# A change to a kernel

A Trainium2 kernel in raw Bass. Each change is traced through the code before it is run; then its result is given, and at the end why.

## The inputs

From the reference program:

~~~python
kernel_name = 'mk_macaron_d2_jaxref_r8_028f56'
~~~

The reference program's inputs, by name, type and shape:

~~~text
L0_attn_hidden_states: float32 [4, 512, 256]
L0_attn_W_in: float32 [256, 4640]
L0_attn_b_in: float32 [4640]
L0_attn_conv_w: float32 [2560, 4]
L0_attn_conv_b: float32 [2560]
L0_attn_A_log: float32 [32]
L0_attn_D_param: float32 [32]
L0_attn_dt_bias: float32 [32]
L0_attn_norm_w: float32 [2048]
L0_attn_W_out: float32 [2048, 256]
L0_attn_b_out: float32 [256]
L0_attn_mup_vector: float32 [4640]
L0_ffn_w_gate: float32 [256, 8]
L0_ffn_w1: float32 [8, 256, 512]
L0_ffn_w3: float32 [8, 256, 512]
L0_ffn_w2: float32 [8, 512, 256]
L1_attn_key: float32 [2, 256, 256]
L1_attn_value: float32 [2, 256, 256]
L1_attn_Wqkv: float32 [768, 256]
L1_attn_Wproj: float32 [256, 256]
L1_attn_bproj: float32 [256]
L1_ffn_gate_w: float32 [256, 32]
L1_ffn_wg: float32 [32, 256, 96]
L1_ffn_wu: float32 [32, 256, 96]
L1_ffn_wd: float32 [32, 96, 256]
L1_ffn_sg: float32 [256, 192]
L1_ffn_su: float32 [256, 192]
L1_ffn_sd: float32 [192, 256]
~~~

## The kernel

This version passes the check below. Parts that the changes do not touch are left out, as marked.

~~~python
import concourse.bass as bass
from concourse import mybir
from contextlib import ExitStack
F32 = mybir.dt.float32
F32R = mybir.dt.float32r
BF16 = mybir.dt.bfloat16
ALU = mybir.AluOpType
ACT = mybir.ActivationFunctionType
AX = mybir.AxisListType.X
P = 128
B, L, D = 4, 512, 256
T = B * L
NT = T // P
KD = D // P
# ... lines 15 to 40 left out
def wait_apart(eng, sem, value, passed):
    eng.wait_ge(sem, value)
    eng.sem_inc(passed, 1)
def product(nc, out, lhs, rhs, start, stop, **kw):
    for n, (a, b) in enumerate(PASSES):
        last = nc.tensor.matmul(out, lhs[a], rhs[b], start=start and n == 0, stop=stop and n == len(PASSES) - 1, **kw)
    return last
# ... lines 48 to 106 left out
class Norm(Part):
# ... lines 108 to 115 left out
        self.psT = [s.ps(f"T{j}") for j in range(4)]
# ... lines 117 to 126 left out
    def vector(self, dve):
        nc, x, xT = self.nc, self.M["x"], self.M["xT"]
# ... lines 129 to 155 left out
    def scalar(self, act):
        nc, x, xT = self.nc, self.M["x"], self.M["xT"]
# ... lines 158 to 173 left out
    def tensor(self, pe):
        for t in range(NT):
            pe.wait_ge(self.s_xn, t + 1)
            if t >= 4:
                pe.wait_ge(self.s_lo, t - 3)
# ... lines 179 to 182 left out
class Logits(Part):
    def __init__(self, nc, M, s, norm, w_dram, E, squash, out):
# ... lines 185 to 190 left out
        self.s_w, self.s_whi, self.s_wlo, self.s_lT, self.s_out, self.s_tok, self.s_cap = (
            s.sem("l_" + n) for n in ("w", "w_hi", "w_lo", "product", "copied", "token_major", "tanh"))
    def sync(self, sp):
        sp.dma_start(self.w[:, :, :], self.w_dram.rearrange("(k p) e -> p k e", p=P)).then_inc(self.s_w, 16)
    def gpsimd(self, pool):
        nc, zero = self.nc, self.M["zero"]
        pool.wait_ge(self.s_w, 16)
        nc.gpsimd.tensor_tensor(self.wr[0][:, :, :], self.w[:, :, :],
                                zero[:, :].unsqueeze(2).to_broadcast([P, KD, self.E]), ALU.add).then_inc(self.s_whi, 1)
# ... lines 200 to 202 left out
    def tensor(self, pe):
        nc, E, xT, norm = self.nc, self.E, self.M["xT"], self.norm
        pe.wait_ge(self.s_wlo, 1)
        for b in range(T // 512):
            pe.wait_ge(norm.s_lo, 4 * b + 4)
# ... lines 208 to 288 left out
class Spread(Part):
# ... lines 290 to 293 left out
    def tensor(self, pe):
        E = self.of.E
# ... lines 296 to 305 left out
class FFN(Part):
# ... lines 307 to 310 left out
        self.NC = NC = len(self.sizes)
        self.two = two = 2 if groups > 1 else 1
        self.rounds = groups // two
        self.steps = [(slot, b, c) for slot in range(two) for b in range(self.NB) for c in range(NC)]
        self.N = len(self.steps)
# ... lines 316 to 333 left out
        self.psO = s.ps("O", (P, 1024))
# ... lines 335 to 340 left out
    def prepare(self, pool, i, j):
        nc, raw, wts = self.nc, self.raw, self.wts
        pool.wait_ge(self.s_raw[j], i * self.LOADED + self.LOADED)
        for n, at in self.full(j):
# ... lines 345 to 348 left out
            nc.gpsimd.tensor_tensor(hi, raw[j][n][at], zero.to_broadcast(hi.shape), ALU.add).then_inc(self.s_whi, 1)
# ... lines 350 to 368 left out
    def scalar(self, act):
        nc, sg, hf, hr, psG, N = self.nc, self.sg, self.hf, self.hr, self.psG, self.N
        two, rounds = self.two, self.rounds
        steps, sizes = self.steps, self.sizes
# ... lines 373 to 383 left out
    def tensor(self, pe):
        nc, wts, hr, psG, psU, psO = self.nc, self.wts, self.hr, self.psG, self.psU, self.psO
        psC, NW = self.psC, self.NW
        NC, NB, N, two, rounds, steps = self.NC, self.NB, self.N, self.two, self.rounds, self.steps
        sizes, lanes = self.sizes, self.lanes
        NF = self.NF
        xT = self.M["xT"]
        def up(i, n):
            slot, b, c = steps[n % N]
            k, j = sizes[c], n % 2
            toks = slice(b * 512, (b + 1) * 512)
            if b == 0 and c == 0:
                pe.wait_ge(self.s_wlo, i * (NW * two) + NW * (n // N * two + slot + 1))
# ... lines 397 to 408 left out
        def down(i, n):
            slot, b, c = steps[n]
            k, j = sizes[c], n % 2
            pe.wait_ge(self.s_hlo, i * N + (n + 1))
            for t in range(4):
                if c == 0 and t % 2 == 0:
                    pe.wait_ge(self.s_out, i * (2 * two * NB) + (2 * (slot * NB + b) + t // 2 + 1))
# ... lines 416 to 430 left out
    def vector(self, dve):
        nc, sg, hf, hr, psU, psO, psC, N = self.nc, self.sg, self.hf, self.hr, self.psU, self.psO, self.psC, self.N
        two, rounds, steps, sizes, groups, weight = self.two, self.rounds, self.steps, self.sizes, self.groups, self.weight
        lanes = self.lanes
        x = self.M["x"]
        def read_out(i, n):
            slot, b, c = steps[n]
            dve.wait_ge(self.s_down, i * N + (n + N + 1))
            if weight is None:
                for u in range(2):
                    cols = slice((b * 4 + 2 * u) * D, (b * 4 + 2 * u + 2) * D)
                    nc.vector.scalar_tensor_tensor(x[:, cols], psO[:, 2 * u * D:2 * (u + 1) * D], 0.5, x[:, cols],
                                                   ALU.mult, ALU.add).then_inc(self.s_out, 1)
                return
            for t in range(4):
                cols = slice((b * 4 + t) * D, (b * 4 + t + 1) * D)
                last = nc.vector.scalar_tensor_tensor(
# ... lines 448 to 494 left out
        "xT": [sb(f"xT_{q}", [P, KD, T], F32R) for q in ("hi", "lo")],
        "ident": sb("ident", [P, P]),
        "zero": sb("zero", [P, 1]),
        "ident16": sb("ident16", [P, P], BF16),
        "sel": sb("sel", [96, 32 * 96], BF16),
# ... lines 500 to 509 left out
def ffn0(nc, M, name, gate, w1, w3, w2, x_loaded=None):
    E = w1.shape[0]
# ... lines 512 to 526 left out
def ffn1(nc, M, name, gate, wg, wu, wd, sg, su, sd):
    E, F = wg.shape[0], wg.shape[2]
# ... lines 529 to 558 left out
def attention(nc, M, name, w_qkv, w_proj, b_proj):
    HEADS, HD = 16, 16
    PAIRS = HEADS // 2
    TB = L // P
    xT, x, ident = M["xT"], M["x"], M["ident"]
    with Stage(nc, name) as keep:
# ... lines 565 to 569 left out
        with Stage(nc, name + "w") as s:
# ... lines 571 to 576 left out
            s_tw, s_tp, s_hi, s_lo, s_v, s_vout, s_mask, s_bias = (
                s.sem(n) for n in ("tw", "tp", "hi", "lo", "v", "v_out", "mask", "bias"))
            def loads(sp):
                sp.dma_start(wn[:, :, :], w_qkv.rearrange("(r p) n -> p r n", p=P)).then_inc(s_w, 16)
                sp.dma_start(pn[:, :, :], w_proj.rearrange("(r p) n -> p r n", p=P)).then_inc(s_p, 16)
                sp.dma_start(bias[:, :], b_proj.rearrange("(a n) -> a n", a=1).to_broadcast([P, D])).then_inc(s_b, 16)
# ... lines 583 to 599 left out
            def _(pe):
# ... lines 601 to 612 left out
                pe.wait_ge(s_lo, KD)
# ... lines 614 to 643 left out
            def _(dve):
                n = [0]
                ones = ident[:, :].rearrange("p (h r) -> p h r", h=2)
# ... lines 647 to 660 left out
                for k in range(KD):
                    dve.wait_ge(s_hi, k + 1)
                    nc.vector.tensor_tensor(values(wv[1], k), columns(k, 2), values(wv[0], k), ALU.subtract)
                    for w, c in ((wq, 0), (wk, 1)):
                        for dst, hi in zip(blocks(w[1], k), blocks(w[0], k)):
                            last = nc.vector.tensor_tensor(dst, columns(k, c), hi, ALU.subtract)
                    last.then_inc(s_lo, 1)
                dve.wait_ge(s_hi, KD + 1)
                nc.vector.tensor_tensor(wp[1][:, :, :].rearrange("p m n -> p (m n)"), psP[:, :],
                                        wp[0][:, :, :].rearrange("p m n -> p (m n)"), ALU.subtract).then_inc(s_lo, 1)
        RING, LAG = 4, 3
        with Stage(nc, name + "m") as s:
# ... lines 673 to 687 left out
            psS = [s.ps(f"S{j}") for j in range(2)]
            psT = [s.ps(f"T{j}") for j in range(2)]
            psC = [s.ps(f"C{j}") for j in range(2)]
            (s_zero, s_vb, s_q, s_k, s_qh, s_kh, s_qs, s_ks, s_sc, s_mx, s_mc, s_mt, s_q2, s_st, s_exp, s_pv, s_cu, s_rc,
             s_ctx, s_chi, s_clo, s_o, s_x) = (s.sem(n) for n in (
                 "zero", "vb", "q", "k", "qh", "kh", "qs", "ks", "score", "max", "maxcols", "maxT", "q2", "scoreT",
                 "exp", "pv", "raw_ctx", "recip", "ctx", "ctx_hi", "ctx_lo", "o", "x"))
            s_chain, s_pool_passed, s_vhi, s_plo = (s.sem(n) for n in ("chain", "pool_passed", "v_hi", "probs_lo"))
            UN = 8
            NU = PAIRS * UN
# ... lines 698 to 717 left out
            def _(pool):
                def fill(b, n, count, after=None):
# ... lines 720 to 723 left out
                    if after is not None:
                        wait_apart(pool, s_pv, after, s_pool_passed)
                    nc.gpsimd.tensor_tensor(vb[:, :, at, 0:HD], v_pair, zero, ALU.add).then_inc(s_vhi, 1)
                    wait_apart(pool, s_vhi, count, s_pool_passed)
                    nc.gpsimd.tensor_tensor(vb[:, :, at, HD:2 * HD], v_pair, vb[:, :, at, 0:HD], ALU.subtract)\
                        .then_inc(s_vb, 1)
                def step(b, n):
                    for u in range(UN):
                        if there(b, n + 1):
                            pool.wait_ge(s_exp, b * NU + ((n + 1) * UN + u + 3))
# ... lines 734 to 744 left out
            def _(pe):
                def project(b, n, w, first, last):
                    if first == 0:
                        pe.wait_ge(s_qs if w is wq else s_ks, b * PAIRS + (n + 1))
                        if w is wq and n - 4 in ROUND:
                            pe.wait_ge(s_x, b * PAIRS + (n - 6))
                        if w is wk and n >= 2:
                            pe.wait_ge(s_q2, b * PAIRS + n)
                    toks = bass.ds(b * L + n // PAIRS * L, L)
                    at = n % PAIRS
                    for p in range(first, last + 1):
                        k, (i, j) = p // 3, PASSES[p % 3]
                        done = nc.tensor.matmul((psQ if w is wq else psK)[:, :], w[i][:, k, 2 * at:2 * at + 2, :, :].rearrange("p h a d -> p (h a d)"),
                                                xT[j][:, k, toks], start=p == 0, stop=p == 5)
                    if last == 5:
                        done.then_inc(s_q if w is wq else s_k, 1)
                def score(b, n, u):
# ... lines 762 to 766 left out
                    pe.wait_ge(s_mx, b * NU + (n * UN + u + 1))
                    nc.tensor.matmul(psS[u % 2][:, :], qs[j][rows, t * P:(t + 1) * P], ks[j][rows, :],
                                     start=True, stop=True).then_inc(s_sc, 1)
                def maxima(b, n):
# ... lines 771 to 777 left out
                    last.then_inc(s_mt, 1)
                def scoreT(b, n, u):
# ... lines 780 to 783 left out
                    pe.wait_ge(s_exp, b * NU + (n * UN + u + 1))
                    nc.tensor.matmul(psT[u % 2][:, :], ks[n % 4][rows, t * P:(t + 1) * P], q2[n % 2][rows, :],
                                     start=True, stop=True).then_inc(s_st, 1)
                def values(b, n, u):
# ... lines 788 to 790 left out
                    pe.wait_ge(s_plo, b * NU + (n * UN + u + 1))
# ... lines 792 to 798 left out
                def output(b, n, tile):
                    m, u = (n - 3) // 2, (n - 3) % 2
                    if tile == 0:
                        pe.wait_ge(s_clo, b * CHUNKS + (m + 1))
                        pe.wait_ge(s_x, b * PAIRS + (n - 2))
                        if there(b, n + 4):
                            pe.wait_ge(s_qs, b * PAIRS + (n + 6))
                    t = 2 * u + tile
                    last = product(nc, psQ[:, tile * D:(tile + 1) * D], [a[:, t * P:(t + 1) * P] for a in cr[m % 2]],
                                   [a[:, bass.ds(b, 1), :].rearrange("p a n -> p (a n)") for a in wp], True, True)
                    if tile == 1:
                        last.then_inc(s_o, 1)
# ... lines 811 to 829 left out
                pe.sem_inc(s_o, 4)
                whole(pe, step)
            @block.scalar
            def _(act):
                def exp(b, n, u):
                    act.wait_ge(s_st, b * NU + (n * UN + u + 1))
                    j = u % RING
                    nc.scalar.activation(pT[j][:, :], psT[u % 2][:, :], ACT.Exp, scale=HD ** -0.5)
                    nc.scalar.activation(pr[j][0][:, :], psT[u % 2][:, :], ACT.Exp, scale=HD ** -0.5).then_inc(s_exp, 1)
# ... lines 839 to 852 left out
                def context_hi(b, m):
                    act.wait_ge(s_ctx, b * CHUNKS + (m + 3))
                    act.wait_ge(s_o, b * PAIRS + (2 * m + 2))
# ... lines 856 to 872 left out
            def _(dve):
                def row_max(b, n, u):
                    dve.wait_ge(s_sc, b * NU + (n * UN + u + 1))
                    nc.vector.tensor_reduce(mx[n % 2][:, u:u + 1], psS[u % 2][:, :], AX, ALU.max).then_inc(s_mx, 1)
                def max_columns(b, n):
                    dve.wait_ge(s_mx, b * NU + (n * UN + UN + 2))
# ... lines 879 to 885 left out
                def shift(b, n):
                    dve.wait_ge(s_mt, b * PAIRS + (n + 1))
                    nc.vector.tensor_tensor(q2[n % 2][:, :], psK[:, :], qs[n % 4][:, :], ALU.add).then_inc(s_q2, 1)
                def stack_q(b, n):
                    dve.wait_ge(s_qh, b * PAIRS + (n + 1))
                    nc.vector.scalar_tensor_tensor(qs[n % 4][:, :], qh[:, :], neg_q[:, 0:1], psQ[:, :],
                                                   ALU.mult, ALU.add).then_inc(s_qs, 1)
                def stack_k(b, n):
                    dve.wait_ge(s_kh, b * PAIRS + (n + 1))
                    nc.vector.scalar_tensor_tensor(ks[n % 4][:, :], kh[:, :], neg_k[:, 0:1], psK[:, :],
                                                   ALU.mult, ALU.add).then_inc(s_ks, 1)
# ... lines 897 to 908 left out
                def output(b, n):
                    m, u = (n - 3) // 2, (n - 3) % 2
                    dve.wait_ge(s_o, b * PAIRS + (n + 2))
                    cols = slice((m * TB + 2 * u) * D, (m * TB + 2 * u + 2) * D)
                    nc.vector.tensor_tensor(x[:, cols], psQ[:, :], x[:, cols], ALU.add).then_inc(s_x, 1)
# ... lines 914 to 941 left out
                dve.sem_inc(s_x, 1)
                whole(dve, step)
def mamba(nc, M, name, w_in, b_in, conv_w, conv_b, a_log, d_param, dt_bias, norm_w, w_out, b_out, mup):
    H, PD, G, S, KW = 32, 64, 8, 32, 4
    DS = H * PD
    GF = DS // G
    HG = H // G
    GK = GF // P
    OX, OB, OC, ODT = DS, 2 * DS, 2 * DS + G * S, 2 * DS + 2 * G * S
    W = NT * H
    x, xT, ident = M["x"], M["xT"], M["ident"]
    with Stage(nc, name) as keep:
# ... lines 954 to 956 left out
        aT = keep.sb("decay_parts", [3 * H, T], BF16)
        sel = keep.sb("select_head", [3 * H, H * P], BF16)
# ... lines 959 to 963 left out
        dsk = keep.sb("d_skip", [P, H])
# ... lines 965 to 967 left out
        with Stage(nc, name + "d") as s:
# ... lines 969 to 978 left out
            s_tr, s_ev, s_aT, s_cp, s_cpt, s_cps, s_tot, s_xb = (
                s.sem(n) for n in ("tr", "ev", "aT", "cp", "cpT", "cps", "tot", "xb"))
            def loads(sp):
# ... lines 982 to 984 left out
                with nc.allow_non_contiguous_dma(reason="parameters of one word a partition"):
                    for src, off, dst in ((conv_b, 0, cbx), (mup, OX, mux), (b_in, OX, bix), (norm_w, 0, nw)):
                        sp.dma_start(dst[:, 0:G * GK], src[off:off + DS].rearrange("(c p) -> p c", p=P)).then_inc(s_par, 16)
                    for src, off, dst in ((conv_b, DS, cbb), (mup, OB, mub), (b_in, OB, bib)):
                        for h in range(2):
                            sp.dma_start(dst[h * S:(h + 1) * S, 0:G], src[off + h * G * S:off + (h + 1) * G * S]
                                         .rearrange("(g s) -> s g", s=S)).then_inc(s_par, 16)
                sp.dma_start(cwx[:, 0:G * GK, :], conv_w[0:DS, :].rearrange("(c p) k -> p c k", p=P)).then_inc(s_par, 16)
                for h in range(2):
                    sp.dma_start(cwb[h * S:(h + 1) * S, 0:G, :], conv_w[DS + h * G * S:DS + (h + 1) * G * S, :]
                                 .rearrange("(g s) k -> s g k", s=S)).then_inc(s_par, 16)
# ... lines 996 to 1022 left out
            psD = s.ps("D")
            psR = [s.ps(f"R{j}", (P, 1024), BF16) for j in range(2)]
            psT = s.ps("T", (H, T))
# ... lines 1026 to 1052 left out
            def _(act):
# ... lines 1054 to 1059 left out
                for j in range(2):
                    act.wait_ge(s_tr, j + 1)
                    nc.scalar.activation(aT[:, j * 1024:(j + 1) * 1024], psR[j][0:3 * H, :], ACT.Copy).then_inc(s_ev, 1)
# ... lines 1063 to 1112 left out
        with Stage(nc, name + "m") as s:
# ... lines 1114 to 1118 left out
            wz, wx, wb, wo, bz = ([[s.sb(f"{n}_{q}{j}", shape, F32R) for q in ("hi", "lo")] for j in range(2)]
                                  for n, shape in (("w_z", [P, KD, GF]), ("w_x", [P, KD, GF]), ("w_bc", [P, KD, 2 * S]),
                                                   ("w_o", [P, GK, D]), ("bias_z", [1, GF])))
            ones = s.sb("ones", [1, P], F32R)
            t0w, t0b = s.sb("tap_scale_x", [P, (G + 1) * GK]), s.sb("tap_bias_x", [P, (G + 1) * GK])
            t0wb, t0bb = s.sb("tap_scale_bc", [2 * S, G + 1]), s.sb("tap_bias_bc", [2 * S, G + 1])
            xr = [s.sb(f"padded{j}", [P, KW - 1 + L]) for j in range(2)]
            acc = [s.sb(f"conv{j}", [P, L]) for j in range(2)]
            feat = [[s.sb(f"x{k}_{j}", [P, L]) for k in range(GK)] for j in range(2)]
            bT, cT = ([s.sb(f"{n}T{j}", [S, L]) for j in range(2)] for n in "bc")
            lt = [s.sb(f"decay{j}", [P, HG, P]) for j in range(2)]
            cb = [s.sb(f"cb{j}", [P, P]) for j in range(2)]
            mt = [s.sb(f"mix{j}", [P, HG, P]) for j in range(2)]
            xs, xdt, xde, xd, ys, yo, yd, yg = ([s.sb(f"{n}{j}", [P, HG, PD]) for j in range(2)] for n in
                                                ("x_tok", "xdt", "xdt_decayed", "x_skip", "y", "y_off", "y_sum", "y_gated"))
            zs = [s.sb(f"z{j}", [P, GF]) for j in range(4)]
            bt = [s.sb(f"b_tok{j}", [P, S]) for j in range(2)]
            state = s.sb("state", [S, HG, PD])
            yt = [[s.sb(f"yT_{q}{j}", [P, GK, P], F32R) for q in ("hi", "lo")] for j in range(2)]
            sq = s.sb("squares", [P, GF])
            ssq, rstd = ([s.sb(f"{n}{j}", [P, 1]) for j in range(2)] for n in ("mean_square", "rstd"))
            psP, psA, psX, psZ, psY, psS, psT, psO = (s.ps(n) for n in
                                                      ("ps_proj", "ps_decay", "ps_x", "ps_cbz", "ps_y", "ps_state", "ps_yT", "ps_out"))
            (s_raw, s_prep, s_w, s_tap, s_pad, s_pr, s_xr, s_t0, s_cc, s_cv, s_ft) = (s.sem(n) for n in (
                "raw", "prep", "weights", "tap", "pad", "proj", "xr", "tap0", "conv_chain", "conv", "feat"))
            (s_a, s_z, s_xt, s_zs, s_xs, s_scan, s_xdt, s_mt, s_xe, s_y, s_st, s_yo, s_ys, s_sc, s_S) = (
                s.sem(n) for n in ("a", "z", "xt", "zs", "xs", "scan", "xdt", "mt", "xe", "y", "st", "yo", "ys",
                                   "state_chain", "state"))
            (s_yd, s_yg, s_yt, s_hi, s_sq, s_lo, s_rs, s_o, s_x) = (
                s.sem(n) for n in ("yd", "yg", "yt", "hi", "sq", "lo", "rs", "o", "x"))
            eps_c, half_c = s.sb("eps", [P, 1]), s.sb("minus_half", [P, 1])
            s_eps = s.sem("eps")
            s_act_passed, s_pool_passed = s.sem("act_passed"), s.sem("pool_passed")
            NB, NC = B, L // P
            N = 2 * NB * NC
            UNITS = 3
            NU = 2 * NB * UNITS
# ... lines 1156 to 1161 stand in the diff
            block = s.block()
            def preparations(slot, g, first=False):
                pool = nc.gpsimd
                z = M["zero"]
                def hi(dst, src):
                    n = dst.shape
                    zero = z[0:n[0], :]
                    zero = (zero.unsqueeze(2) if len(n) == 3 else zero).to_broadcast(n)
                    return lambda: pool.tensor_tensor(dst, src, zero, ALU.add)
                def lo(dst, src, hi_):
                    return lambda: pool.tensor_tensor(dst, src, hi_, ALU.subtract)
                out = [lambda: pool.tensor_tensor(raw_z[:, :, :], raw_z[:, :, :],
                                                  mup_z[:, :].unsqueeze(1).to_broadcast([P, KD, GF]), ALU.mult),
                       lambda: pool.tensor_tensor(bias_z[:, :], bias_z[:, :], mup_z[0:1, :], ALU.mult),
                       lambda: pool.tensor_tensor(raw_o[:, :, :], raw_o[:, :, :],
                                                  nw[:, bass.ds(g * GK, GK)].unsqueeze(2).to_broadcast([P, GK, D]),
                                                  ALU.mult)]
                tensors = [(w[slot], r) for w, r in ((wz, raw_z), (wx, raw_x), (wb, raw_bc), (wo, raw_o))]
                out += [hi(w[0][:, :, :], r[:, :, :]) for w, r in tensors] + [hi(bz[slot][0][:, :], bias_z[:, :])]
                out += [lo(w[1][:, :, :], r[:, :, :], w[0][:, :, :]) for w, r in tensors]
                out += [lo(bz[slot][1][:, :], bias_z[:, :], bz[slot][0][:, :])]
                return out
            PREP = 13
            CARRY = {n + 1: (1, 2 * n, min(2 * n + 2, PREP)) for n in range(7)}
            CARRY.update({n + 20: (0, 2 * n, min(2 * n + 2, PREP)) for n in range(7)})
            @block.sync
            def _(sp):
                def load(g):
                    def cols(off, n):
                        return w_in[:, bass.ds(g * n + off, n)].rearrange("(k p) n -> p k n", p=P)
                    sp.dma_start(raw_z[:, :, :], cols(0, GF)).then_inc(s_raw, 16)
                    sp.dma_start(raw_x[:, :, :], cols(OX, GF)).then_inc(s_raw, 16)
                    sp.dma_start(raw_bc[:, :, 0:S], cols(OB, S)).then_inc(s_raw, 16)
                    sp.dma_start(raw_bc[:, :, S:2 * S], cols(OC, S)).then_inc(s_raw, 16)
# ... lines 1196 to 1210 left out
            def prep(pool, slot, g, a, b, base, count):
                ops = preparations(slot, g)
                for n in range(a, b):
                    if n == 0:
                        pool.wait_ge(s_raw, count * (LOADS * 16) + LOADS * 16)
                    if n in (3, 8):
                        pool.wait_ge(s_prep, base + n)
                    if n == 2:
                        wait_apart(pool, s_prep, base + 2, s_pool_passed)
                    last = ops[n]()
                    last.then_inc(s_prep, 1)
                if b == PREP:
                    pool.wait_ge(s_prep, base + PREP)
                    pool.sem_inc(s_w, 1)
            @block.gpsimd
            def _(pool):
                pool.sem_inc(s_xe, 2)
                nc.gpsimd.memset(eps_c[:, :], EPS)
                nc.gpsimd.memset(half_c[:, :], -0.5)
                for j in range(2):
                    nc.gpsimd.memset(xr[j][:, 0:KW - 1], 0.0)
                nc.gpsimd.memset(ones[:, :].bitcast(F32), 1.0).then_inc(s_pad, 1)
                n = [0]
                for w, m, bi_, cb_, tw, tb in ((cwx, mux, bix, cbx, t0w, t0b), (cwb, mub, bib, cbb, t0wb, t0bb)):
                    nc.gpsimd.tensor_tensor(tw[:, :], w[:, :, KW - 1], m[:, :], ALU.mult)
                    link(pool, s_tap, n, nc.gpsimd.tensor_tensor(tb[:, :], w[:, :, KW - 1], bi_[:, :], ALU.mult))
                    link(pool, s_tap, n, nc.gpsimd.tensor_tensor(tb[:, :], tb[:, :], cb_[:, :], ALU.add))
                prep(pool, 0, 0, 0, PREP, 0, 0)
                with pool.Fori(0, ROUNDS) as it:
                    for n in range(N + 2):
# ... lines 1241 to 1255 stand in the diff
                                .then_inc(s_xe, 1)
                        if 1 <= n <= N:
                            p = n - 1
                            pool.wait_ge(s_ys, it * N + (p + 2))
                            pool.wait_ge(s_xe, it * N + (p + 3))
                            nc.gpsimd.tensor_tensor(yd[p % 2][:, :, :], ys[p % 2][:, :, :], xd[p % 2][:, :, :], ALU.add)\
                                .then_inc(s_yd, 1)
                        if n >= 2:
                            p = n - 2
                            pool.wait_ge(s_sq, it * N + (p + 1))
                            nc.gpsimd.tensor_tensor(ssq[p % 2][:, :], ssq[p % 2][:, :], eps_c[:, :], ALU.add)\
                                .then_inc(s_eps, 1)
                            pool.wait_ge(s_eps, it * N + (p + 1))
                            nc.gpsimd.tensor_tensor(rstd[p % 2][:, :], ssq[p % 2][:, :], half_c[:, :], ALU.pow)\
                                .then_inc(s_rs, 1)
                        if n in CARRY:
                            slot, a, e = CARRY[n]
                            if a == 0:
                                pool.wait_ge(s_o, it * N + (1 if slot else N // 2 + 1))
                            k = 1 if slot else 2
                            prep(pool, slot, it * 2 + 1 if slot else it * 2 + 2, a, e,
                                 it * (2 * PREP) + k * PREP, it * 2 + k)
            def unit_at(it, mm, c):
                return it * NU + (mm * UNITS + c)
            def cols_at(it, mm, c):
                return it * (2 * GK) + (mm // NB * GK + c)
            @block.tensor
            def _(pe):
                def project(it, mm, c, first=False):
                    slot, b = mm // NB % 2, mm % NB
                    if b == 0 and c == 0:
                        pe.wait_ge(s_w, it * 2 + (mm // NB + 1))
                    if not first:
                        pe.wait_ge(s_t0, unit_at(it, mm, c))
                    w = wb if c == 2 else wx
                    k0, m = (0, 2 * S) if c == 2 else (c * P, P)
                    for k in range(KD):
# ... lines 1293 to 1366 stand in the diff
                    u = unit_at(it, mm, c)
# ... lines 1368 to 1373 stand in the diff
                    mu_, bi_, tw, tb = (mub, bib, t0wb, t0bb) if c == 2 else (mux, bix, t0w, t0b)
                    nc.scalar.activation(xr[j][0:m, KW - 1:], psP[0:m, :], ACT.Identity, bias=bi_[:, col],
                                         scale=mu_[:, col]).then_inc(s_xr, 1)
                    nc.scalar.activation(acc[j][0:m, :], psP[0:m, :], ACT.Identity, bias=tb[:, col],
                                         scale=tw[:, col]).then_inc(s_t0, 1)
                def unit_out(it, mm, c, first=False):
                    u = unit_at(it, mm, c)
                    j = (mm * UNITS + c) % 2
                    act.wait_ge(s_cv, u + 1)
                    if c < 2:
                        nc.scalar.activation(feat[mm % 2][c][:, :], acc[j][:, :], ACT.Silu).then_inc(s_ft, 1)
                    else:
                        nc.scalar.activation(bT[mm % 2][:, :], acc[j][0:S, :], ACT.Silu)
                        nc.scalar.activation(cT[mm % 2][:, :], acc[j][S:2 * S, :], ACT.Silu).then_inc(s_ft, 1)
                act.sem_inc(s_zs, 1)
                act.sem_inc(s_xs, 1)
                act.wait_ge(s_tap, 4)
                act.wait_ge(s_pad, 1)
                for c in range(UNITS):
                    unit_in(0, 0, c, first=c < 2)
                    unit_out(0, 0, c)
                with act.Fori(0, ROUNDS) as it:
                    for n in range(N + 2):
                        if n < N:
                            slot, b, c = steps[n]
                            mm, j = n // NC, n % 2
                            if c < UNITS:
                                unit_in(it, mm + 1, c)
                            act.wait_ge(s_z, it * N + (n + 1))
                            act.wait_ge(s_xe, it * N + (n + 1))
                            nc.scalar.activation(zs[n % 4][:, :], psZ[:, P:P + GF], ACT.Silu)
                            nc.scalar.activation(cb[j][:, :], psZ[:, 0:P], ACT.Copy).then_inc(s_zs, 1)
                            act.wait_ge(s_xt, it * N + (n + 1))
                            act.wait_ge(s_xdt, it * N + (n + 2))
# ... lines 1408 to 1415 stand in the diff
                            nc.scalar.activation(sq[:, :], yg[p % 2][:, :, :].rearrange("p h d -> p (h d)"), ACT.Square,
                                                 scale=GF ** -0.5, accum_out=ssq[p % 2][:, :]).then_inc(s_sq, 1)
                            act.wait_ge(s_yt, it * N + (p + 1))
                            nc.scalar.activation(yt[p % 2][0][:, :, :], psT[:, 0:GF].rearrange("p (k t) -> p k t", k=GK),
# ... lines 1420 to 1444 stand in the diff
                            p = n - 2
                            dve.wait_ge(s_yd, it * N + (p + 1))
                            dve.wait_ge(s_zs, it * N + (p + 2))
                            nc.vector.tensor_tensor(yg[p % 2][:, :, :], yd[p % 2][:, :, :],
                                                    zs[p % 4][:, :].rearrange("p (h d) -> p h d", h=HG), ALU.mult)\
                                .then_inc(s_yg, 1)
                        if n < N:
# ... lines 1452 to 1457 stand in the diff
                                                         delta[:, :], 0.0, ALU.mult, ALU.add).then_inc(s_scan, 1)
                            dve.wait_ge(s_xt, it * N + (n + 1))
# ... lines 1460 to 1467 stand in the diff
                            tt, j = tile(p), p % 2
                            heads = bass.ds(it * (2 * HG) + slot * HG, HG)
                            dve.wait_ge(s_y, it * N + (p + 1))
                            y3 = psY[:, :].rearrange("p (o h d) -> p o h d", o=2, h=HG)
                            if c > 0:
                                nc.vector.tensor_tensor(yo[j][:, :, :], y3[:, 1],
                                                        cp[:, tt, heads].unsqueeze(2).to_broadcast([P, HG, PD]), ALU.mult)\
                                    .then_inc(s_yo, 1)
                                dve.wait_ge(s_yo, it * NS + (st_at(p - 1) + 1))
                                nc.vector.tensor_tensor(ys[j][:, :, :], y3[:, 0], yo[j][:, :, :], ALU.add).then_inc(s_ys, 1)
                            else:
                                nc.vector.tensor_copy(ys[j][:, :, :], y3[:, 0]).then_inc(s_ys, 1)
                            if c < NC - 1:
                                ps3 = psS[0:S, 0:GF].rearrange("s (h d) -> s h d", h=HG)
                                dve.wait_ge(s_st, it * NS + (st_at(p) + 1))
                                if c == 0:
                                    nc.vector.tensor_copy(state[:, :, :], ps3).then_inc(s_S, 1)
                                else:
                                    nc.vector.tensor_tensor(
                                        state[:, :, :], state[:, :, :],
                                        tot[:, tt, heads].unsqueeze(2).to_broadcast([S, HG, PD]), ALU.mult)\
                                        .then_inc(s_sc, 1)
                                    dve.wait_ge(s_sc, it * (2 * NB * (NC - 2)) + (p // NC * (NC - 2) + c))
                                    nc.vector.tensor_tensor(state[:, :, :], ps3, state[:, :, :], ALU.add).then_inc(s_S, 1)
                        if n >= 3:
                            p = n - 3
                            cols = slice(tile(p) * D, (tile(p) + 1) * D)
                            dve.wait_ge(s_o, it * N + (p + 2))
                            dve.wait_ge(s_rs, it * N + (p + 1))
                            nc.vector.scalar_tensor_tensor(x[:, cols], psO[:, 0:D], rstd[p % 2][:, 0:1], x[:, cols],
                                                           ALU.mult, ALU.add).then_inc(s_x, 1)
                        if 2 <= n < N + 2:
                            p = n - 2
                            dve.wait_ge(s_hi, it * N + (p + 1))
                            nc.vector.tensor_tensor(yt[p % 2][1][:, :, :], psT[:, 0:GF].rearrange("p (k t) -> p k t", k=GK),
                                                    yt[p % 2][0][:, :, :], ALU.subtract).then_inc(s_lo, 1)
# ... lines 1504 to 1533 left out
~~~

## The check

Each version is built for the chip and then run in the instruction-level simulator with its race detector on. The run must end, and the outputs must be finite and agree with the reference within bounds. A version can fail by a data race, a semaphore race, a deadlock, NaN or inf, wrong values, a read of memory that it has not written, or a refusal by the build. The simulator fills memory that was never written with NaN and refuses most reads of bytes that still belong to an earlier tile.

## Change 1, to the kernel above

~~~diff
--- before.py
+++ after.py
@@ -1156,6 +1156,7 @@
             NS = 2 * NB * (NC - 1)
             ROUNDS = G // 2
             LOADS = 7
+            TAPS = ((0, 1, 2), (3, 4), (5, 6), (7, 8))
             steps = [(slot, b, c) for slot in range(2) for b in range(NB) for c in range(NC)]
             tile = lambda n: steps[n][1] * NC + steps[n][2]
             st_at = lambda n: n // NC * (NC - 1) + n % NC
@@ -1241,15 +1242,15 @@
                         if n < N:
                             slot, b, c = steps[n]
                             j = n % 2
-                            wait_apart(pool, s_xs, it * N + (n + 2), s_pool_passed)
-                            heads = bass.ds(it * (2 * HG) + slot * HG, HG)
-                            nc.gpsimd.tensor_tensor(xd[j][:, :, :], xs[j][:, :, :],
-                                                    dsk[:, heads].unsqueeze(2).to_broadcast([P, HG, PD]), ALU.mult)
                             pool.wait_ge(s_scan, it * N + (n + 2))
                             pool.wait_ge(s_zs, it * N + (n + 2))
                             nc.gpsimd.tensor_tensor(mt[j][:, :, :], lt[j][:, :, :],
                                                     cb[j][:, :].unsqueeze(1).to_broadcast([P, HG, P]), ALU.mult)\
                                 .then_inc(s_mt, 1)
+                            wait_apart(pool, s_xs, it * N + (n + 2), s_pool_passed)
+                            heads = bass.ds(it * (2 * HG) + slot * HG, HG)
+                            nc.gpsimd.tensor_tensor(xd[j][:, :, :], xs[j][:, :, :],
+                                                    dsk[:, heads].unsqueeze(2).to_broadcast([P, HG, PD]), ALU.mult)
                             pool.wait_ge(s_xdt, it * N + (n + 2))
                             nc.gpsimd.tensor_tensor(xde[j][:, :, :], xdt[j][:, :, :],
                                                     lt[j][:, :, P - 1:P].to_broadcast([P, HG, PD]), ALU.mult)\
@@ -1293,74 +1294,86 @@
                         last = product(nc, psP[0:m, :], [a[:, k, k0:k0 + m] for a in w[slot]],
                                        [a[:, k, b * L:(b + 1) * L] for a in xT], k == 0, k == KD - 1)
                     last.then_inc(s_pr, 1)
+                def decays(it, n):
+                    slot, tt = steps[n][0], tile(n)
+                    pe.wait_ge(s_scan, it * N + (n + 1))
+                    for h in range(HG):
+                        last = nc.tensor.matmul(psA[:, h * P:(h + 1) * P],
+                                                sel[:, bass.ds(it * (2 * HG * P) + (slot * HG + h) * P, P)],
+                                                aT[:, tt * P:(tt + 1) * P], start=True, stop=True)
+                    last.then_inc(s_a, 1)
+                def gate(it, n):
+                    (slot, b, c), mm, tt = steps[n], n // NC, tile(n)
+                    chunk = slice(c * P, (c + 1) * P)
+                    if c == 0:
+                        pe.wait_ge(s_ft, unit_at(it, mm + 1, 0))
+                    pe.wait_ge(s_zs, it * N + (n + 1))
+                    nc.tensor.matmul(psZ[:, 0:P], bT[mm % 2][:, chunk], cT[mm % 2][:, chunk], start=True, stop=True)
+                    for k in range(KD):
+                        product(nc, psZ[:, P:P + GF], [a[:, k, tt * P:(tt + 1) * P] for a in xT],
+                                [a[:, k, :] for a in wz[slot]], k == 0, False)
+                    nc.tensor.matmul(psZ[:, P:P + GF], ones[:, :], bz[slot][0][:, :], start=False, stop=False)
+                    nc.tensor.matmul(psZ[:, P:P + GF], ones[:, :], bz[slot][1][:, :], start=False, stop=True)\
+                        .then_inc(s_z, 1)
+                def tokens(it, n):
+                    mm, c = n // NC, steps[n][2]
+                    chunk = slice(c * P, (c + 1) * P)
+                    pe.wait_ge(s_xs, it * N + (n + 1))
+                    pe.wait_ge(s_xdt, it * N + (n + 1))
+                    for k in range(GK):
+                        nc.tensor.transpose(psX[:, k * P:(k + 1) * P], feat[mm % 2][k][:, chunk], ident[:, :])
+                    nc.tensor.transpose(psX[:, GF:GF + S], bT[mm % 2][:, chunk], ident[0:S, 0:S]).then_inc(s_xt, 1)
+                def mix(it, p):
+                    (slot, b, c), mm, j = steps[p], p // NC, p % 2
+                    pe.wait_ge(s_mt, it * N + (p + 1))
+                    pe.wait_ge(s_ys, it * N + (p + 1))
+                    if c > 0:
+                        pe.wait_ge(s_S, it * NS + (st_at(p - 1) + 2))
+                        nc.tensor.matmul(psY[:, GF:2 * GF], cT[mm % 2][:, c * P:(c + 1) * P],
+                                         state[:, :, :].rearrange("s h d -> s (h d)"), start=True, stop=True)
+                    for h in range(HG):
+                        last = nc.tensor.matmul(psY[:, h * PD:(h + 1) * PD], mt[j][:, h, :], xdt[j][:, h, :],
+                                                start=True, stop=True)
+                    last.then_inc(s_y, 1)
+                    if c < NC - 1:
+                        pe.wait_ge(s_xe, it * N + (p + 3))
+                        pe.wait_ge(s_S, it * NS + (st_at(p) + 1))
+                        nc.tensor.matmul(psS[0:S, 0:GF], bt[j][:, :], xde[j][:, :, :].rearrange("p h d -> p (h d)"),
+                                         start=True, stop=True).then_inc(s_st, 1)
+                def turn(it, p):
+                    pe.wait_ge(s_yg, it * N + (p + 1))
+                    pe.wait_ge(s_lo, it * N + (p + 1))
+                    for k in range(GK):
+                        last = nc.tensor.transpose(
+                            psT[:, k * P:(k + 1) * P],
+                            yg[p % 2][:, :, :].rearrange("p h d -> p (h d)")[:, k * P:(k + 1) * P], ident[:, :])
+                    last.then_inc(s_yt, 1)
+                def output(it, p):
+                    pe.wait_ge(s_lo, it * N + (p + 2))
+                    pe.wait_ge(s_x, it * N + (p + 1))
+                    for k in range(GK):
+                        last = product(nc, psO[:, 0:D], [a[:, k, :] for a in yt[p % 2]],
+                                       [a[:, k, :] for a in wo[steps[p][0]]], k == 0, k == GK - 1)
+                    last.then_inc(s_o, 1)
                 pe.sem_inc(s_o, 1)
                 for c in range(UNITS):
                     project(0, 0, c, first=c == 0)
                 with pe.Fori(0, ROUNDS) as it:
                     for n in range(N + 3):
+                        if n < N and steps[n][2] < UNITS:
+                            project(it, n // NC + 1, steps[n][2])
                         if n < N:
-                            slot, b, c = steps[n]
-                            mm, tt = n // NC, tile(n)
-                            if c < UNITS:
-                                project(it, mm + 1, c)
-                            if c == 0:
-                                pe.wait_ge(s_ft, unit_at(it, mm + 1, 0))
-                            chunk = slice(c * P, (c + 1) * P)
-                            pe.wait_ge(s_scan, it * N + (n + 1))
-                            for h in range(HG):
-                                last = nc.tensor.matmul(psA[:, h * P:(h + 1) * P],
-                                                        sel[:, bass.ds(it * (2 * HG * P) + (slot * HG + h) * P, P)],
-                                                        aT[:, tt * P:(tt + 1) * P], start=True, stop=True)
-                            last.then_inc(s_a, 1)
-                            pe.wait_ge(s_zs, it * N + (n + 1))
-                            nc.tensor.matmul(psZ[:, 0:P], bT[mm % 2][:, chunk], cT[mm % 2][:, chunk], start=True, stop=True)
-                            for k in range(KD):
-                                product(nc, psZ[:, P:P + GF], [a[:, k, tt * P:(tt + 1) * P] for a in xT],
-                                        [a[:, k, :] for a in wz[slot]], k == 0, False)
-                            nc.tensor.matmul(psZ[:, P:P + GF], ones[:, :], bz[slot][0][:, :], start=False, stop=False)
-                            nc.tensor.matmul(psZ[:, P:P + GF], ones[:, :], bz[slot][1][:, :], start=False, stop=True)\
-                                .then_inc(s_z, 1)
-                            pe.wait_ge(s_xs, it * N + (n + 1))
-                            pe.wait_ge(s_xdt, it * N + (n + 1))
-                            for k in range(GK):
-                                nc.tensor.transpose(psX[:, k * P:(k + 1) * P], feat[mm % 2][k][:, chunk], ident[:, :])
-                            nc.tensor.transpose(psX[:, GF:GF + S], bT[mm % 2][:, chunk], ident[0:S, 0:S]).then_inc(s_xt, 1)
+                            decays(it, n)
+                        if n < N:
+                            gate(it, n)
                         if 1 <= n <= N:
-                            p = n - 1
-                            slot, b, c = steps[p]
-                            mm, j = p // NC, p % 2
-                            pe.wait_ge(s_mt, it * N + (p + 1))
-                            pe.wait_ge(s_ys, it * N + (p + 1))
-                            if c > 0:
-                                pe.wait_ge(s_S, it * NS + (st_at(p - 1) + 2))
-                                nc.tensor.matmul(psY[:, GF:2 * GF], cT[mm % 2][:, c * P:(c + 1) * P],
-                                                 state[:, :, :].rearrange("s h d -> s (h d)"), start=True, stop=True)
-                            for h in range(HG):
-                                last = nc.tensor.matmul(psY[:, h * PD:(h + 1) * PD], mt[j][:, h, :], xdt[j][:, h, :],
-                                                        start=True, stop=True)
-                            last.then_inc(s_y, 1)
-                            if c < NC - 1:
-                                pe.wait_ge(s_xe, it * N + (p + 3))
-                                pe.wait_ge(s_S, it * NS + (st_at(p) + 1))
-                                nc.tensor.matmul(psS[0:S, 0:GF], bt[j][:, :], xde[j][:, :, :].rearrange("p h d -> p (h d)"),
-                                                 start=True, stop=True).then_inc(s_st, 1)
+                            mix(it, n - 1)
+                        if n < N:
+                            tokens(it, n)
                         if n >= 3:
-                            p = n - 3
-                            pe.wait_ge(s_lo, it * N + (p + 2))
-                            pe.wait_ge(s_x, it * N + (p + 1))
-                            for k in range(GK):
-                                last = product(nc, psO[:, 0:D], [a[:, k, :] for a in yt[p % 2]],
-                                               [a[:, k, :] for a in wo[steps[p][0]]], k == 0, k == GK - 1)
-                            last.then_inc(s_o, 1)
+                            output(it, n - 3)
                         if 2 <= n < N + 2:
-                            p = n - 2
-                            pe.wait_ge(s_yg, it * N + (p + 1))
-                            pe.wait_ge(s_lo, it * N + (p + 1))
-                            for k in range(GK):
-                                last = nc.tensor.transpose(
-                                    psT[:, k * P:(k + 1) * P],
-                                    yg[p % 2][:, :, :].rearrange("p h d -> p (h d)")[:, k * P:(k + 1) * P], ident[:, :])
-                            last.then_inc(s_yt, 1)
+                            turn(it, n - 2)
             @block.scalar
             def _(act):
                 def unit_in(it, mm, c, first=0):
@@ -1368,6 +1381,7 @@
                     j = (mm * UNITS + c) % 2
                     if not first:
                         act.wait_ge(s_cv, u - 1)
+                        act.wait_ge(s_ft, u - 1)
                     wait_apart(act, s_pr, u + 1, s_act_passed)
                     m = 2 * S if c == 2 else P
                     col = bass.ds(it * 2 + mm // NB, 1) if c == 2 else bass.ds(cols_at(it, mm, c), 1)
@@ -1408,8 +1422,8 @@
                             nc.scalar.activation(bt[j][:, :], psX[:, GF:GF + S], ACT.Copy)
                             nc.scalar.activation(xs[j][:, :, :], psX[:, 0:GF].rearrange("p (h d) -> p h d", h=HG),
                                                  ACT.Copy).then_inc(s_xs, 1)
-                            if c < UNITS:
-                                unit_out(it, mm + 1, c)
+                            if c > 0:
+                                unit_out(it, mm + 1, c - 1)
                         if n >= 2:
                             p = n - 2
                             act.wait_ge(s_yg, it * N + (p + 1))
@@ -1420,25 +1434,26 @@
                                                  ACT.Copy).then_inc(s_hi, 1)
             @block.vector
             def _(dve):
-                def conv(it, mm, c):
+                def tap(it, mm, q):
+                    c, k = q // (KW - 1), q % (KW - 1)
                     u = unit_at(it, mm, c)
                     j = (mm * UNITS + c) % 2
                     m = 2 * S if c == 2 else P
-                    dve.wait_ge(s_xr, u + 1)
-                    dve.wait_ge(s_t0, u + 1)
+                    if k == 0:
+                        dve.wait_ge(s_xr, u + 1)
+                        dve.wait_ge(s_t0, u + 1)
+                    else:
+                        dve.wait_ge(s_cc, it * (2 * NU) + ((mm * UNITS + c) * 2 + k))
                     w = cwb if c == 2 else cwx
                     col = bass.ds(it * 2 + mm // NB, 1) if c == 2 else bass.ds(cols_at(it, mm, c), 1)
-                    for k in range(KW - 1):
-                        tap = KW - 2 - k
-                        if k:
-                            dve.wait_ge(s_cc, it * (2 * NU) + ((mm * UNITS + c) * 2 + k))
-                        nc.vector.scalar_tensor_tensor(
-                            acc[j][0:m, :], xr[j][0:m, tap:tap + L], w[:, col, tap], acc[j][0:m, :],
-                            ALU.mult, ALU.add).then_inc(s_cv if k == KW - 2 else s_cc, 1)
+                    t = KW - 2 - k
+                    nc.vector.scalar_tensor_tensor(
+                        acc[j][0:m, :], xr[j][0:m, t:t + L], w[:, col, t], acc[j][0:m, :],
+                        ALU.mult, ALU.add).then_inc(s_cv if k == KW - 2 else s_cc, 1)
                 for sem in (s_scan, s_xdt, s_ys, s_S, s_lo, s_x):
                     dve.sem_inc(sem, 1)
-                for c in range(UNITS):
-                    conv(0, 0, c)
+                for q in range(UNITS * (KW - 1)):
+                    tap(0, 0, q)
                 with dve.Fori(0, ROUNDS) as it:
                     for n in range(N + 3):
                         if 2 <= n < N + 2:
@@ -1452,6 +1467,7 @@
                             slot, b, c = steps[n]
                             mm, tt, j = n // NC, tile(n), n % 2
                             heads = bass.ds(it * (2 * HG) + slot * HG, HG)
+                            tap(it, mm + 1, TAPS[c][0])
                             dve.wait_ge(s_a, it * N + (n + 1))
                             dve.wait_ge(s_xe, it * N + (n + 1))
                             nc.vector.tensor_tensor_scan(lt[j][:, :, :].rearrange("p h i -> p (h i)"), psA[:, :],
@@ -1460,8 +1476,8 @@
                             nc.vector.tensor_tensor(xdt[j][:, :, :], psX[:, 0:GF].rearrange("p (h d) -> p h d", h=HG),
                                                     dt[:, tt, heads].unsqueeze(2).to_broadcast([P, HG, PD]), ALU.mult)\
                                 .then_inc(s_xdt, 1)
-                            if c < UNITS:
-                                conv(it, mm + 1, c)
+                            for q in TAPS[c][1:]:
+                                tap(it, mm + 1, q)
                         if 1 <= n <= N:
                             p = n - 1
                             slot, b, c = steps[p]
~~~

### Trace

Step 1, the diff hunk by hunk.
- Adds the constant `TAPS`.
- Pool: `mt` (waits `s_scan`, `s_zs`) moves ahead of `xd` (`wait_apart` on `s_xs`); `xde` stays third.
- PE: the body becomes `decays`, `gate`, `tokens`, `mix`, `turn`, `output`. `mix(n-1)` now comes before `tokens(n)`, and the `s_ft` wait comes after `decays`. Banks: psP, psA, psZ, psX, psY, psS, psT, psO.
- Act `unit_in`: an added `act.wait_ge(s_ft, u - 1)`.
- Act: `unit_out(it, mm + 1, c - 1)` if `c > 0`, in place of `unit_out(..., c)` if `c < UNITS`. Buffers: acc, feat, bT, cT.
- DVE: `conv` becomes `tap(q)`; one tap runs before the scan, the rest after `xdt`. Semaphores: `s_xr`, `s_t0`, `s_cc`, `s_cv`.

Step 2, tap arithmetic. KW-1 = 3, so q 0-2 is unit 0, 3-5 unit 1, 6-8 unit 2. Over c = 0..3 the taps run 0,1,2 | 3,4 | 5,6 | 7,8: all nine, in order, once. N = 32 and NC = 4, so every mm gets a full set. `s_cc` rises twice per unit (k = 0, 1). Tap 5 waits for unit\*2+2, which taps 3 and 4 supply; tap 7 waits for unit\*2+1, which tap 6 supplies. `s_cv` rises at k = 2, once per unit. The last mm = 7 gives unit 24 of the round, which is `it*24 + 24`, the first of the next round since NU = 24. The counts hold across rounds.

Step 3, acc and xr reuse. Can `unit_in(u)` overwrite `acc[u%2]` while unit u-2 is live? The last tap of u-2 makes `s_cv` u-1, and its Silu makes `s_ft` u-1; both are waited for.
- c=0 needs unit 1 of the former mm, put out at that mm's c=2.
- c=1 needs unit 2, put out at c=3.
- c=2 needs unit 0 of the same mm, put out at c=1.

Each `unit_out` stands earlier in the act program, so the new wait can always be met. In the prologue, `unit_in(0,0,2)` waits for `s_ft` 1, given by `unit_out(0,0,0)`. For c==2 the two Silus end in order on a FIFO engine and the second carries the increment. `xr[j]` is read only by taps, so `s_cv` closes it.

Step 4, is a finished unit late for its reader? Unit 2 of mm+1 goes out at act step c=3, and `gate` at the next c=0 waits `s_ft >= unit_at(it, mm + 1, 0)`: for mm=1, it\*24+6, six units. `decays` now precedes that wait but reads only `sel` and `aT`. `mix` and `tokens` come after `gate` on the PE queue, so their feat, bT and cT reads are covered.

Step 5, does unit_out overwrite feat, bT or cT still being read? It writes index (mm+1)%2, last used by mm-1. The last reader is `mix(4mm-1)` on PE step 4mm, for cT. Act writes feat at step 4mm+1 and cT at 4mm+3, each after `act.wait_ge(s_xt, n + 1)`, raised by `tokens(n)`, which is queued later than those reads. The Trainium skill's TensorE page has matmuls start and complete in program order, so that wait orders them.

Step 6, Pool reorder. `mt[j]` was last read by `mix(n-2)`. Formerly the `s_xs` wait stood before the write; what orders it now? `s_scan` n+2 means scan(n) finished; scan(n) waited `s_a` n+1 from `decays(n)` on PE step n, and `mix(n-2)` ran on PE step n-1. Closed. `cb[j]` is ready at `s_zs` n+2, and its overwrite waits `s_xe` n+1, from xde(n-2), later than mt(n-2). `xd` still precedes `xde`, so the `s_xe` p+3 wait before `yd` still covers `xd(p)`, and act's `s_xe` n+1 still covers the read of `xs[j]` by xd(n-2). These operations stay within each core's own partitions. `xde[j]` is protected from `mix(n-2)` by the same `s_a` chain.

Step 7, PSUM banks.
- psA: `decays(n)` waits for scan(n-1).
- psZ: `gate(n)` waits `s_zs` n+1, so both act reads of n-1 are done.
- psX: `tokens(n)` waits for xs(n-1) and xdt(n-1).
- psY: `mix(n-1)` waits `s_ys` n, so ys(n-2) is done, with the `yo` read ahead of it.
- psS: `s_S` st_at(p)+1 means every earlier copy out is done.
- psP: `project` waits `s_t0` u.
- psT, psO: `output` still precedes `turn`, with unchanged waits.

No bank meets two engines.

Step 8, the other buffers touched by swapping `mix(n-1)` and `tokens(n)`. `xdt[j]` and `bt[j]` are rewritten only after `s_xt` n+1, hence after `mix(n-2)`. `state` is rewritten after `s_y` of the `mix` that reads it. Moving `mix` earlier only strengthens what `s_xt` implies. `ys(n-1)` waits `s_y`, but DVE has already passed `s_xt` n+1, so nothing leaned on the old order.

Step 9, deadlock at a middle step n. PE: `mix(n-1)` needs mt(n-1) and xde(n-1). Those need scan(n-1), zs(n-1), xs(n-1) and xdt(n-1), which depend on `decays(n-1)`, `gate(n-1)` and `tokens(n-1)` of PE step n-1. None needs `tokens(n)`. It also needs ys(n-2) and the state of n-2, from DVE step n-1.

DVE: the first tap at step n stands before the scan and, for c=0 or 1, needs act `unit_in` of step n. That needs `project` at the head of PE step n, and act step n-1 ended. Act n-1 ends with hi(n-3), from `turn(n-3)` on PE step n-1. That needs yg(n-3), the head of DVE step n-1, and lo(n-4), the end of DVE n-2. `output(n-4)` ahead of it needs x(n-5), also DVE n-2. Nothing leads back to DVE step n.

Taps 5 and 7 need only DVE's own `s_cc`. Act at c=2 waits in `unit_out` for tap 5, before DVE's scan; at c=3 for tap 8, behind xdt(n), which needs `tokens(n)` and so xs(n-1). Is xs(n) behind that `unit_out`? No, xs(n) is issued before it. No cycle.

Step 10, first and last trips. At n=0, `decays`, `gate` and `tokens` meet the starting 1s of `s_scan`, `s_zs`, `s_xs`, `s_xdt`, and `gate` needs `s_ft` 3, given by the act prologue. DVE's prologue of nine taps follows act's units in order. At n=N only `mix(31)`, `output(29)` and `turn(30)` run, then `output(30)` and `turn(31)`, then `output(31)`: each index once.

Step 11, build. Operands keep their former shapes and engines. Are dynamic operands exposed to a new kind of wait? `unit_in` and `xd` keep `wait_apart`; `mt` has static addresses; `tap` keeps DVE waits before a dynamic column as `conv` did. Three waits before one instruction already stand in `mix`. The helper names are local to their functions. The left-out lines of other stages are not touched.

Step 12, weighing. No fault was found. The riskiest new access is the early `mt[j]` write against `mix(n-2)`, closed by `pool.wait_ge(s_scan, it * N + (n + 2))` through `s_a`; next comes `acc` reuse, closed by `act.wait_ge(s_ft, u - 1)`. The forecast is a pass, with the leftover risk in a long wait cycle.

Verdict before the run: it passes the check (chance of passing: 88 in 100).

### Result

The version failed with a data race.

~~~text
RaceCondition: Single-core race (core 0)
READ(ssmm_xdt0) without proper synchronization with prior op WRITE(ssmm_xdt0) which is DVE instruction #571, but this READ is only synchronized with DVE instructions through #570.
Prior Instruction I-7416 : DVE TensorTensor out=[dt.float32@ssmm_xdt0_set:[[256, 128], [1, 256]]] in=[dt.float32@ssmm_ps_x_set:[[512, 128], [1, 256]], dt.float32@ssm_dt_set:R[DVE_tmp_7421][[512, 128], [1, 4], [0, 64]]] op=AluOpType.mult  update:S[ssmm_xdt]++1
Current Instruction I-4905 :  PE Matmult wait:S[ssmm_ys]>=R[PE_tmp_4830] out=[dt.float32@ssmm_ps_y_set:[[512, 128], [1, 64]]] in=[dt.float32@ssmm_xdt0_set:[[256, 128], [1, 64]], dt.float32@ssmm_mix0_set:[[512, 128], [1, 128]]] start_tensor_calc=True stop_tensor_calc=True tile_size=(128, 128) tile_position=(0, 0) 
~~~

## Trying a fix

The message sets PE Matmult I-4905, the `psY` product in `mix`, against DVE TensorTensor I-7416, number 571, which writes `xdt0`; the read is ordered only through DVE 570. `mix(p)` waits for `s_mt` p+1, and `mt(p)` needs `s_scan` p+2, but DVE issues `xdt(p)` after that scan. `s_ys` p+1 covers only step p-1. Formerly `tokens(p+1)` came first and its `s_xdt` wait, p+2, covered `xdt(p)`, since the count starts at 1. Calling `mix(it, n - 1)` before `tokens(it, n)` removed that cover. The repair must supply `s_xdt` p+2 before the head products. A wait there keeps the new order and Pool's early `mt`. `bt` lost the `s_xs` wait likewise, but `s_xe` p+3 covers it: Pool passes `s_xs` p+2 before `xde(p)`.

~~~diff
--- before.py
+++ after.py
@@ -1332,4 +1332,5 @@
                         nc.tensor.matmul(psY[:, GF:2 * GF], cT[mm % 2][:, c * P:(c + 1) * P],
                                          state[:, :, :].rearrange("s h d -> s (h d)"), start=True, stop=True)
+                    pe.wait_ge(s_xdt, it * N + (p + 2))
                     for h in range(HG):
                         last = nc.tensor.matmul(psY[:, h * PD:(h + 1) * PD], mt[j][:, h, :], xdt[j][:, h, :],
~~~

The wait counts the starting 1 and the p+1 writes through `xdt(p)`, in every round. That write needs `tokens(p)`, issued on PE one step before `mix(p)`, so no new cycle arises. All loop increments of `s_xdt` come from DVE in order, so no count races. At most three waits stand before one instruction. The other cover from `tokens`, for `bt`, survives through Pool. What remains is a second race hidden by this one. Chance of passing: 90 in 100.

The patched version passed the check.

The pass confirms that the added `s_xdt` wait closes the race; the patched version was not run on a chip. It cures the fault and keeps both reorderings. "`s_ys` p+1 covers only step p-1" is false: for p ≥ 1 it means ys(p-1), which DVE issues after xdt(p). Only p = 0 of a round was open; elsewhere the wait adds no order. Calling `mix` before `tokens` was also only half the trigger: Pool's earlier `mt` took away a second guard.

## Why change 1 failed

Only p = 0 of a round was open. There `pe.wait_ge(s_ys, it * N + (p + 1))` is met by the starting `sem_inc` or by the last round's final ys, neither of which follows the new xdt(0).

The passing kernel had guards in two places. The `s_xdt` and `s_xs` waits of `tokens` were one. The other was Pool's `wait_apart` on `s_xs`, which stood ahead of `mt`; act issues xs(n) only after `act.wait_ge(s_xdt, it * N + (n + 2))`, so `s_mt` carried the xdt write to PE. The change moved both behind, and either one left in place would have covered the read.

The rule is that a read needs a semaphore path from another engine's write; the Trainium skill's big-picture page has engines synchronize only through semaphores.

A chip could therefore read old `xdt0` bytes if `mt(0)` wins the race (not run).

The trace in hindsight. Step 8 went wrong at "nothing leaned on the old order". "Moving `mix` earlier only strengthens what `s_xt` implies" is true, but it says nothing of what `mix` itself must wait for. The step checked only when `xdt[j]` is rewritten after `mix`, never that the write of the same p precedes the read.

Step 6 asked what replaces the moved `s_xs` wait for the old reader of `mt[j]`, but not what `s_mt` stopped carrying to PE.

Step 9 names xde(n-1) and xdt(n-1) among the needs of `mix`. That list serves its search for a cycle, but it does not show that the read of `xdt` is guarded: the `s_xe` wait comes after the `xdt` matmuls and only under `if c < NC - 1`.

Listing the waits of `mix(0)` in the first round shows the gap: `s_mt` 1 gives scan(0) and zs(0), and `s_ys` 1 is the starting increment. Step 12's "No fault was found" falls with this.

To carry over. When a block moves ahead of another on its queue, or a wait moves behind an increment, list, for each operand that it reads and another engine writes, which remaining wait implies the write. Do this at the first trip too, where a starting increment may already satisfy that wait.
